# A change to a kernel

A Trainium2 kernel in raw Bass for eight cores. Each change is traced through the code before it is run; then its result is given, and at the end why.

## The inputs

The reference program's inputs, by name, type and shape, before any split over the cores:

~~~text
L0_attn_hidden_states: float32 [8, 2048, 1024]
L0_attn_Wq: float32 [256, 1024]
L0_attn_Wk: float32 [256, 1024]
L0_attn_Wv: float32 [1024, 1024]
L0_attn_Wo: float32 [1024, 1024]
L0_attn_g_weight: float32 [64]
L0_ffn_W1: float32 [4096, 1024]
L0_ffn_b1: float32 [4096]
L0_ffn_W2: float32 [1024, 4096]
L0_ffn_b2: float32 [1024]
~~~

## The kernel

This version passes the check below. Parts that the changes do not touch are left out, as marked.

~~~python
import contextlib
import math
import numpy as np
import concourse.bass as bass
import concourse.mybir as mybir
from concourse.bass_utils import run_bass_kernel_spmd
F32 = mybir.dt.float32
BF16 = mybir.dt.bfloat16
AF = mybir.ActivationFunctionType
ALU = mybir.AluOpType
AX = mybir.AxisListType.X
T = 2048
D = 1024
E = 64
FF = 4096
NT = 16
KD = 8
NI = 32
NJ = 32
SC = 1.0 / math.sqrt(32.0)
BI = 4.0 / math.sqrt(32.0)
KB = 1024
SBUF_BASE = 16512
EMPTIED_BY = {"q": "D", "k": "D", "qk": "D", "qg": "A", "qv": "A", "s": "A",
              "vk": "A", "v": "A", "kx": "A", "q2": "A", "vv": "A", "v1": "A", "t": "A",
              "wo": "D", "th": "D"}
TH_SLOT = 26
TH2_J = 20
def ln_tiles(i):
    if i == 0:
        return (5,)
    if i == 1:
        return (6, 7)
    return (i + 6,) if i <= 9 else ()
def turned_first(i):
    return (i + 4,) if i in (1, 2) else (i + 5,) if 3 <= i <= 10 else ()
def turned_late(i):
    return {0: (4,), 2: (7,)}.get(i, ())
def own_unit(n):
    if 16 <= n < 28:
        return ("kx", n)
    return ("v", n) if n % 16 == 15 else ("vk", n)
def side_unit(i):
    B, ph = i // 4, i % 4
    if i < 16:
        base = 16 + 4 * (B - 1)
        if ph == 2:
            return ("qk", B + 1)
        if ph == 3:
            return ("qv" if B else "qg", B + 1)
        if B:
            return (("vv", base), ("v1", base + 2))[ph]
    elif B < 7 and ph in (1, 2):
        return (("qk", "qg")[ph - 1], B + 1)
    return None
def side_value(B):
    return 16 + 4 * (B - 2) + 3
def value_unit(n):
    if not 16 <= n < 28:
        return own_unit(n)
    m, r = divmod(n - 16, 4)
    return (("vv", n), ("vv", n - 1), ("v1", n), ("qv", m + 2))[r]
def square_unit(B):
    return ("qv" if 2 <= B <= 4 else "qg", B)
N_FIRST = 18
N_SETUP = 27
def unit_table():
    order = [("q", 0), ("k", 0), ("qg", 0)]
    for i in range(NI):
        order += [("s", i)]
        if i == 0:
            order += [("vk", 0)]
        order += [("t", t) for t in turned_first(i)]
        if i + 1 < NI:
            order += [own_unit(i + 1)]
            if (i + 1) % 16:
                order += [("q2", i + 1)]
        order += [("t", t) for t in turned_late(i)]
        if i >= 19:
            order += [("wo", i - 3)]
        if side_unit(i) is not None:
            order += [side_unit(i)]
        if i == TH_SLOT:
            order += [("th", 0)]
    return order + [("wo", 29), ("wo", 30), ("wo", 31)]
UNITS = unit_table()
UID = {u: n for n, u in enumerate(UNITS)}
A_DONE = []
D_DONE = []
# ... lines 90 to 92 left out
PAIR_NO = [(n - UID[("s", 31)]) % 2 for n in range(len(UNITS))]
# ... lines 94 to 97 left out
LAST_ON_PAIR = [max([m for m in range(n) if PAIR_NO[m] == PAIR_NO[n]], default=None)
                for n in range(len(UNITS))]
LOADS = [("a1", n) for n in range(16)] + [("t1", n) for n in range(13)]
LOADS += [("t2", 0), ("t1", 13), ("t2", 1), ("t1", 14), ("t2", 2), ("t1", 15)]
LOADS += [("t2", n) for n in range(3, 16)]
LID = {x: n for n, x in enumerate(LOADS)}
STG = [n % 2 for n in range(len(LOADS))]
STG[LID[("t2", 14)]] = 1
STG[LID[("t2", 15)]] = 1
ORD = [STG[:n + 1].count(STG[n]) for n in range(len(LOADS))]
Q_BEFORE = {("a1", 2): 3, ("a1", 6): 4, ("a1", 9): 5, ("a1", 13): 6, ("t1", 1): 7}
T_PE = 4
A1_DVE = list(range(10, 16))
A1_ACT = list(range(16, 26))
def updates(i):
    return i + 1 if i < 15 else i
def pair_of(g):
    if g < 4:
        return ("SS", "ST", "ST", "W")[g]
    return ("SS", "ST", "W", "Y")[g % 4]
def build_program():
    nc = bass.Bass("TRN2", target_bir_lowering=False)
    x_d = nc.dram_tensor("x", [T, D], F32, kind="ExternalInput").ap()
    wqk_d = nc.dram_tensor("wqk", [2, 128, KD, 256], F32, kind="ExternalInput").ap()
    wv_d = nc.dram_tensor("wv", [2, KD, 128, 512], F32, kind="ExternalInput").ap()
    wo_d = nc.dram_tensor("wo", [KD, 2, 128, 512], F32, kind="ExternalInput").ap()
    g_d = nc.dram_tensor("g128", [128, 1], F32, kind="ExternalInput").ap()
    w1_d = nc.dram_tensor("w1r", [16, 4, 128, 512], F32, kind="ExternalInput").ap()
    b1_d = nc.dram_tensor("b1r", [128, 32], F32, kind="ExternalInput").ap()
    w2_d = nc.dram_tensor("w2r", [16, 4, 128, 512], F32, kind="ExternalInput").ap()
    b2_d = nc.dram_tensor("b2r", [1, D], F32, kind="ExternalInput").ap()
    out_d = nc.dram_tensor("out", [T, D], F32, kind="ExternalOutput").ap()
    res_scr = nc.dram_tensor("res_scr", [T, D], F32, kind="Internal").ap()
    def at(name, shape, dt, off_kb):
        return nc.alloc_sbuf_tensor_at(name, shape, dt,
                                       offset=SBUF_BASE + int(off_kb * KB))
# ... lines 134 to 155 left out
    ident = at("ident", [128, 128], BF16, 196.25)
    hio = at("hio", [128, 8], F32, 48.25)
    htmp = at("htmp", [128, 8], F32, 48.5)
    hmask = at("hmask", [128, 8], F32, 48.75)
    wo = at("wo_sb", [128, KD, D], BF16, 100)
    yT = at("yT", [128, NT, KD, 128], BF16, 116)
    qblk = at("qblk", [128, 2, 8, 512], BF16, 148)
    qkT = at("qkT", [128, 2, 2, 512], BF16, 164)
# ... lines 164 to 169 left out
    qf1 = at("qf1", [128, 2, 2, 512], BF16, 185)
    st0 = at("st0", [128, 512], BF16, 189)
    st1 = at("st1", [128, 2, 256], BF16, 190)
    ysq = at("ysq", [128, 512], BF16, 191)
    ytm = at("ytm", [128, 2, 512], BF16, 192)
    L0 = at("L0", [128, 8, 8, 16], BF16, 194)
    L1 = at("L1", [128, 8, 8], BF16, 196)
    KX = at("KX", [128, 8, 64], BF16, 196.5)
    tril = at("tril", [128, 128], BF16, 197.5)
    tril05 = at("tril05", [128, 128], BF16, 197.75)
    tio = at("tio", [128, 8, 16], F32, 198)
    Ix = at("Ix", [128, 8, 25], BF16, 198.5)
    Bh = at("Bh", [128, 8], F32, 199)
    mio = at("mio", [128, 2, 4], F32, 199.25)
    mtmp = at("mtmp", [128, 4], F32, 199.5)
    m1 = at("m1", [128, 2, 4], F32, 199.75)
    C_G, C_EPS, C_BI, C_Z, C_O, C_J = 0, 1, 2, 3, 4, 12
    C_S1, C_S2, C_TH, C_T1, C_T1N, C_T2, C_T2N = 5, 6, 7, 8, 9, 10, 11
    C_A1, C_A2 = 16, 32
    C_B1 = 48
    C_ST = 80
    C_MV = 104
    C_SD = 108
    C_RC = 110
    C_SS = 112
    C_SR = 128
    C_RI = 144
    C_ONES = 256
    def cc(col, n=1):
        return consts[:, col:col + n]
    nc.const_aps.register(F32, 0.0, cc(C_Z))
    nc.const_aps.register(F32, 1.0, cc(C_O))
    pSS = nc.alloc_psum_tensor("pSS", [128, 1024], F32)
    pST = nc.alloc_psum_tensor("pST", [128, 1024], F32)
    pY = nc.alloc_psum_tensor("pY", [128, 1024], F32)
    pW = nc.alloc_psum_tensor("pW", [128, 1024], F32)
    PAIR = {"SS": pSS, "ST": pST, "Y": pY, "W": pW}
    def out_bank(n):
        t = (pSS, pSS, pST, pST, pW, pW, pY, pY)[n % 8]
        return t[:, 512 * (n % 2):512 * (n % 2) + 512]
    def bank(key, half=0):
        t = (pSS, pW, pY)[PAIR_NO[UID[key]]]
        return t[:, 512 * half:512 * half + 512]
    def banks(key):
        return (pSS, pW, pY)[PAIR_NO[UID[key]]][:]
    ctx = contextlib.ExitStack()
    def S(name):
        return ctx.enter_context(nc.semaphore(name))
    class Ring:
        def __init__(self, name, k):
            self.s = [S(f"{name}{n}") for n in range(k)]
        def inc(self, dma, i):
            dma.then_inc(self.s[i % len(self.s)], 16)
        def wait_done(self, e, i):
            e.wait_ge(self.s[i % len(self.s)], 16 * (i // len(self.s) + 1))
    dC = S("dC"); dB2 = S("dB2"); dX = Ring("dX", 4); dA2 = Ring("dA2", 2)
    dQK = [S("dQK0"), S("dQK1")]; dV0 = [S("dV0a"), S("dV0b")]; dV1 = [S("dV1a"), S("dV1b")]; dWO = S("dWO")
    dQS = S("dQS"); dQP = S("dQP"); dQR = S("dQR"); dYT = Ring("dYT", 2); dXS = Ring("dXS", 2)
    dRS = Ring("dRS", 2); dRL = Ring("dRL", 2); dO = Ring("dO", 2)
    dL = [S("dL0"), S("dL1")]
    sIO = S("sIO"); sMS = S("sMS"); sSU = S("sSU")
    sLB = S("sLB"); sLA = S("sLA"); sLS = S("sLS"); sLR = S("sLR"); sXN = S("sXN")
    pWU = S("pWU"); pYD = S("pYD"); pU = S("pU"); pH = S("pH")
    pTH = S("pTH"); pO = S("pO"); pT = S("pT")
    aT = S("aT"); aW = S("aW"); aYS = S("aYS"); aRS = S("aRS"); aS0 = S("aS0")
    sA1 = S("sA1"); sA1D = S("sA1D"); sA2 = S("sA2"); aG = S("aG")
    dQM = S("dQM"); dMK = S("dMK"); dW = S("dW"); dKF = S("dKF"); dRD = S("dRD"); dRC = S("dRC")
    dNM = S("dNM"); dS1 = S("dS1"); sTR = S("sTR"); sTH = S("sTH"); sTC = S("sTC")
    sWOG = S("sWOG"); sT1 = S("sT1"); sT2 = S("sT2"); sTA = S("sTA")
    dRB = S("dRB"); dRX = S("dRX"); dOE = S("dOE")
    def load_done(e, key):
        n = LID[key]
        e.wait_ge(dL[STG[n]], 16 * ORD[n])
    def unit_filled(e, key):
        e.wait_ge(pWU, UID[key] + 1)
    def unit_emptied(e, key):
        if EMPTIED_BY[key[0]] == "A":
            e.wait_ge(aW, A_DONE[UID[key]])
        else:
            e.wait_ge(dW, D_DONE[UID[key]])
    def bank_free(e, key):
        m = LAST_ON_PAIR[UID[key]]
        if m is not None:
            unit_emptied(e, UNITS[m])
    def q_ready(e, B):
        unit_emptied(e, ("qk" if B else "q", B))
    def k_ready(e, B):
        unit_emptied(e, ("qk" if B else "k", B))
    TURN = (pW, pSS, pST, pY)
    def turned(e, t):
        if t < T_PE:
            e.wait_ge(aT, t + 1)
        else:
            unit_emptied(e, ("t", t))
    def values(n):
        return v2[:, n - 16, :] if 16 <= n < 28 else vk[:, n % 2, 0:512]
    def q_block(e, B, heads, done):
        q_ready(e, B)
        for h in heads:
            e.dma_start(out=qblk[16 * h:16 * h + 16, B % 2, h, :],
                        in_=qkT[16 * h:16 * h + 16, B % 2, 0, :]).then_inc(done, 16)
    def sync_stream(e):
        def x_in(t):
            dX.inc(e.dma_start(out=xr[:, t % 4, :],
                               in_=x_d[t * 128:(t + 1) * 128, :]), t)
        def x_next(t):
            e.wait_ge(sXN, t + 1)
            if t == 0:
                e.wait_ge(dQK[0], 16)
            elif t <= 2:
                e.wait_ge(dV0[t - 1], 16)
            if t + 4 < NT:
                x_in(t + 4)
        for t in range(4):
            x_in(t)
        e.dma_start(out=cc(C_G), in_=g_d).then_inc(dC, 16)
        e.dma_start(out=consts[:, C_B1:C_B1 + 32], in_=b1_d).then_inc(dC, 16)
        def q_raw(B):
            q_ready(e, B)
            for g in range(2):
                e.dma_start(out=qf1[64:128, B % 2, g, :],
                            in_=qkT[64 * g:64 * g + 64, B % 2, 0, :]).then_inc(dQR, 16)
        def y_out(i):
            e.wait_ge(dNM, i + 1)
            if i >= 2:
                dYT.wait_done(e, i - 2)
            dYT.inc(e.dma_start(
                out=yT[:, i % 16, 4 * (i // 16):4 * (i // 16) + 4, :],
                in_=ytm[:, i % 2, :].rearrange("p (b i) -> p b i", b=4, i=128),
                transpose=True), i)
        def res_out(c):
            unit_emptied(e, ("wo", 16 + c))
            dRS.inc(e.dma_start(out=res_scr[c * 128:(c + 1) * 128, :],
                                in_=rst[:, c % 2, :]), c)
        for t in range(3):
            x_next(t)
        e.wait_ge(sMS, 4)
        q_raw(0)
        for t in (3, 4):
            x_next(t)
        for i in range(NI):
            if i >= 1:
                y_out(i - 1)
            for t in ln_tiles(i):
                x_next(t)
            if side_unit(i) is not None and side_unit(i)[0] == "qk":
                q_block(e, i // 4 + 1, range(4), dQS)
                q_raw(i // 4 + 1)
            if i >= 19:
                res_out(i - 19)
        y_out(31)
        dYT.wait_done(e, 31)
        for n in range(16):
            if n < 3:
# ... lines 324 to 329 left out
        def res_in(n):
            t, dh = (n % 16), n // 16
            if n >= 2:
                e.wait_ge(dOE, n - 1)
            dRL.inc(e.dma_start(out=res[:, n % 2, :],
                                in_=res_scr[t * 128:(t + 1) * 128,
                                            dh * 512:(dh + 1) * 512]), n)
            if n >= 2:
                e.wait_ge(dRX, n - 1)
            dXS.inc(e.dma_start(out=xs[:, n % 2, :],
                                in_=x_d[t * 128:(t + 1) * 128,
                                        dh * 512:(dh + 1) * 512]), n)
        def final_out(n):
            t, dh = (n % 16), n // 16
            e.wait_ge(dOE, n + 1)
            dO.inc(e.dma_start(out=out_d[t * 128:(t + 1) * 128,
                                         dh * 512:(dh + 1) * 512],
                               in_=osb[:, n % 2, :]), n)
# ... lines 348 to 359 left out
    def gp_stream(e):
# ... lines 361 to 364 left out
               allow_small_or_imprecise_dtypes=True).then_inc(sIO, 1)
        e.iota(mio[:, 0, :], [[-8, 4]], base=0, channel_multiplier=1,
               allow_small_or_imprecise_dtypes=True).then_inc(sIO, 1)
        e.iota(mio[:, 1, :], [[-16, 4]], base=-64, channel_multiplier=1,
               allow_small_or_imprecise_dtypes=True).then_inc(sIO, 1)
        e.wait_ge(sSU, N_FIRST)
        e.memset(m1[:], 0.0).then_inc(sMS, 1)
        e.memset(kf1[:].rearrange("p a g t -> p (a g t)"), 1.0).then_inc(sMS, 1)
        e.memset(qf1[:].rearrange("p a g t -> p (a g t)"), 1.0).then_inc(sMS, 1)
        e.memset(qblk[:, 1, :, :].rearrange("p h t -> p (h t)").bitcast(F32),
                 0.0).then_inc(sMS, 1)
        for t in range(3):
            dX.wait_done(e, t)
        e.dma_start(out=wqk[:, 0, :, :], in_=wqk_d[0]).then_inc(dQK[0], 16)
# ... lines 379 to 383 left out
        def slot(i):
            e.wait_ge(dMK, i + 1)
        for n in range(2):
            slot(n)
            e.dma_start(out=wv[:, 1, 4 * n:4 * n + 4, :],
                        in_=wv_d[1, 4 * n:4 * n + 4].rearrange("k p f -> p k f")
                        ).then_inc(dV1[n], 16)
        q_block(e, 1, range(4, 8), dQP)
        for n, i in enumerate((3, 4, 5, 7)):
            if i == 7:
                q_block(e, 2, range(4, 8), dQP)
            slot(i)
            e.dma_start(
                out=wo[:, 2 * n:2 * n + 2, :].rearrange("p k (h f) -> p (k h) f",
# ... lines 398 to 401 left out
        e.dma_start(out=wqk[:, 1, :, :], in_=wqk_d[1]).then_inc(dQK[1], 16)
        e.dma_start(out=b2bc[:], in_=b2_d.broadcast_to([128, D])).then_inc(dB2, 16)
        for n, (kind, u) in enumerate(LOADS):
            if (kind, u) in Q_BEFORE:
                q_block(e, Q_BEFORE[(kind, u)], range(4, 8), dQP)
            before = [m for m in range(n) if STG[m] == STG[n]]
            if before:
                was, wu = LOADS[before[-1]]
# ... lines 410 to 413 left out
                else:
                    e.wait_ge({"t1": sT1, "t2": sT2}[was], wu + 1)
            src = w1_d[u] if kind in ("a1", "t1") else w2_d[u]
            e.dma_start(out=stg[:, STG[n], :].rearrange("p (m f) -> p m f", m=4, f=512),
                        in_=src.rearrange("m p f -> p m f")).then_inc(dL[STG[n]], 16)
    def vec_stream(e):
        su = [0]
        def pub(ins):
            su[0] += 1
            ins.then_inc(sSU, 1)
        def fence():
            e.wait_ge(sSU, su[0])
        def ln_a(t):
            dX.wait_done(e, t)
            s6 = C_ST + 12 * (t % 2)
            e.bn_stats(cc(s6, 6), xr[:, t % 4, 0:512]).then_inc(sLB, 1)
            e.bn_stats(cc(s6 + 6, 6), xr[:, t % 4, 512:1024]).then_inc(sLB, 1)
            e.wait_ge(sLB, 2 * t + 2)
            e.bn_aggr(cc(C_MV + 2 * (t % 2), 2), cc(s6, 12)).then_inc(sLA, 1)
        def ln_b(t):
            e.wait_ge(sLS, t + 1)
            e.reciprocal(cc(C_RC + t % 2), cc(C_SD + t % 2)).then_inc(sLR, 1)
            if t >= T_PE + 2:
                unit_filled(e, ("t", t - 2))
            elif t >= 2:
                e.wait_ge(pT, t - 1)
            e.wait_ge(sLR, t + 1)
            e.tensor_scalar(xn_tm[:, t % 2, :], xr[:, t % 4, :],
                            cc(C_MV + 2 * (t % 2)), cc(C_RC + t % 2),
                            ALU.subtract, ALU.mult).then_inc(sXN, 1)
        pub(e.memset(cc(C_EPS), 1e-5))
        pub(e.memset(cc(C_BI), BI))
# ... lines 446 to 464 left out
        pub(e.tensor_tensor(L0[:, :, 1:8, :],
                            Ix[:, :, 0:16].unsqueeze(2).broadcast_to([128, 8, 7, 16]),
                            window, ALU.add))
        pub(e.tensor_tensor(L1[:], Ix[:, :, 0:8], Ix[:, :, 8:16], ALU.add))
        pub(e.tensor_copy(KX[:, :, 0:24], Ix[:, :, 0:24]))
        pub(e.tensor_copy(KX[:, :, 24:48], Ix[:, :, 1:25]))
        fence()
# ... lines 472 to 482 left out
        ln_b(3)
        e.wait_ge(sIO, 4)
        e.wait_ge(sMS, 1)
        pub(e.tensor_scalar(mtmp[0:32], mio[0:32, 0, :], 0.0, 1.0 / 32, ALU.is_ge,
                            ALU.mult))
        pub(e.tensor_scalar(mtmp[32:64], mio[32:64, 0, :], 32.0, 1.0 / 32, ALU.is_ge,
                            ALU.mult))
        pub(e.tensor_scalar(mtmp[64:128], mio[64:128, 1, :], 0.0, 0.25, ALU.is_ge,
                            ALU.mult))
        fence()
        pub(e.scalar_tensor_tensor(m1[0:32, 0, :], mio[0:32, 0, :], 7.0, mtmp[0:32],
                                   ALU.is_le, ALU.mult))
        pub(e.scalar_tensor_tensor(m1[32:64, 1, :], mio[32:64, 0, :], 39.0,
                                   mtmp[32:64], ALU.is_le, ALU.mult))
        pub(e.scalar_tensor_tensor(
            m1[64:128, :, :], mio[64:128, 1, :].unsqueeze(1).broadcast_to([64, 2, 4]),
            15.0, mtmp[64:128].unsqueeze(1).broadcast_to([64, 2, 4]), ALU.is_le,
            ALU.mult))
        pub(e.memset(m1[32:33, 0, :], 1.0))
        pub(e.memset(m1[0:1, 1, :], 1.0))
        pub(e.tensor_scalar(tril05[:], t2, 0.0, 0.5, ALU.is_ge, ALU.mult))
        assert su[0] == N_SETUP
        def empty_first(kind, half):
            unit_filled(e, (kind, 0))
            e.tensor_copy(qkT[:, 0, half, :], bank((kind, 0))).then_inc(dW, 1)
        def empty_qk(B):
            unit_filled(e, ("qk", B))
            e.tensor_copy(qkT[:, B % 2, :, :].rearrange("p a t -> p (a t)"),
                          banks(("qk", B))).then_inc(dW, 1)
        def features_k(i):
            b = i % 2
            unit_emptied(e, own_unit(i))
            kx = vk[:, b, 512:1024].rearrange("p (h f) -> p h f", h=8, f=64)
            k16 = kx[:, :, 0:16]
            p0 = list(k16.ap[0])
            e.tensor_tensor(kf0[:, b, :, 0, :], k16, kx[:, :, 48:64], ALU.mult)
            e.tensor_tensor(
                kf0[:, b, :, 2:8:2, :],
                bass.AP(k16.tensor, k16.offset, [p0, [64, 8], [0, 3], [1, 16]]),
                bass.AP(k16.tensor, k16.offset + 2, [p0, [64, 8], [2, 3], [1, 16]]),
                ALU.mult)
            e.tensor_tensor(
                kf0[:, b, :, 1:8:2, :],
                bass.AP(k16.tensor, k16.offset, [p0, [64, 8], [0, 4], [1, 16]]),
                bass.AP(k16.tensor, k16.offset + 24, [p0, [64, 8], [2, 4], [1, 16]]),
                ALU.mult)
            o1 = kf1[:, b, :, :]
            q1 = list(o1.ap[0])
            e.tensor_tensor(
                bass.AP(o1.tensor, o1.offset, [q1, [160, 2], [8, 4], [1, 8]]),
                bass.AP(k16.tensor, k16.offset, [p0, [256, 2], [64, 4], [1, 8]]),
                bass.AP(k16.tensor, k16.offset + 8, [p0, [256, 2], [64, 4], [1, 8]]),
                ALU.mult)
            e.tensor_copy(
                bass.AP(o1.tensor, o1.offset + 64, [q1, [128, 2], [16, 4], [1, 16]]),
                bass.AP(k16.tensor, k16.offset, [p0, [256, 2], [64, 4], [1, 16]])
            ).then_inc(dKF, 1)
        def rms_and_scale(i):
            b = i % 2
            e.wait_ge(aRS, i + 1)
            ri = cc(C_RI + 8 * b, 8)
            e.reciprocal(ri, cc(C_SR + 8 * b, 8)).then_inc(dRC, 1)
            if i >= 2:
                dYT.wait_done(e, i - 2)
            e.wait_ge(dRC, i + 1)
            e.tensor_tensor(
                ytm[:, b, :].rearrange("p (h f) -> p h f", h=8, f=E),
                pY[:, 512 * b:512 * b + 512].rearrange("p (h f) -> p h f", h=8, f=E),
                ri.unsqueeze(2).broadcast_to([128, 8, E]), ALU.mult).then_inc(dNM, 1)
        def empty_wo(i):
            c = i - 16
            unit_filled(e, ("wo", i))
            if c >= 2:
                dRS.wait_done(e, c - 2)
            e.tensor_copy(rst[:, c % 2, :], banks(("wo", i))).then_inc(dW, 1)
        def abs_sum(key, col):
            load_done(e, key)
            e.tensor_reduce(cc(col), stg[:, STG[LID[key]], :], AX, ALU.add,
                            apply_absolute_value=True).then_inc(sA1D, 1)
        def abs_sum2(n):
            dA2.wait_done(e, n)
            e.tensor_reduce(cc(C_A2 + n), stg2[:, n % 2, :], AX, ALU.add,
                            apply_absolute_value=True).then_inc(sA2, 1)
        def threshold(src, n, col):
            e.tensor_scalar(cc(C_TH), src, 1.0 / (FF * D), 1e-8, ALU.mult,
                            ALU.max).then_inc(sTH, 1)
            e.wait_ge(sTH, n + 1)
            e.tensor_scalar(cc(col), cc(C_TH), 0.5, None, ALU.mult).then_inc(sTC, 1)
            e.tensor_scalar(cc(col + 1), cc(C_TH), -0.5, None,
                            ALU.mult).then_inc(sTC, 1)
            e.wait_ge(sTC, 2 * n + 2)
        tern = [0]
        def ternary(dst, key, col, done, part=slice(0, 2048)):
            load_done(e, key)
            src = stg[:, STG[LID[key]], part]
            dst = dst[:, part]
            e.tensor_single_scalar(dst, src, cc(col + 1), ALU.is_lt).then_inc(sTA, 1)
            tern[0] += 1
            e.wait_ge(sTA, tern[0])
            last = e.scalar_tensor_tensor(dst, src, cc(col), dst, ALU.is_gt,
                                          ALU.subtract)
            if part.stop == 2048:
                last.then_inc(done, 1)
        def ternary1(u, part=slice(0, 2048)):
            if u >= 3:
                e.wait_ge(pH, 4 * (u - 2))
            s = (2 * u) % 6
            ternary(w1t[:, s:s + 2, :, :].rearrange("p s k f -> p (s k f)"),
                    ("t1", u), C_T1, sT1, part)
        def ternary2(u):
            if u == 0:
                for c in (14, 15):
                    dRS.wait_done(e, c)
            if u >= 4:
                e.wait_ge(pH, {4: 56, 5: 60}.get(u, 64))
            if u >= 14:
                e.wait_ge(pO, 16)
            ternary(w2t[u][:].rearrange("p j f -> p (j f)"), ("t2", u), C_T2, sT2)
        empty_first("q", 0)
        q_ready(e, 0)
        for h in range(8):
            e.tensor_scalar(qblk[:, 0, h, :], qkT[:, 0, 0, :], hmask[:, h:h + 1], None,
                            ALU.mult).then_inc(dQM, 1)
        empty_first("k", 1)
        ln_a(4)
        e.wait_ge(sMS, 2)
        for i in range(NI):
            B = i // 4
            b = i % 2
            unit_emptied(e, ("s", i))
            e.tensor_tensor(Am[:, b, :, :], Am[:, b, :, :],
                            tril[:].unsqueeze(1).broadcast_to([128, 8, 128]),
                            ALU.mult).then_inc(dMK, 1)
            if i == 0:
                ln_b(4)
# ... lines 618 to 626 left out
            if i % 16 < 15:
                e.wait_ge(pU, updates(i))
                e.tensor_tensor(
                    st1[:].rearrange("p g (j f) -> p g j f", j=4, f=E),
                    pST[:, 512:1024].rearrange("p (g j f) -> p g j f", g=2, j=4, f=E),
                    m1[:].unsqueeze(3).broadcast_to([128, 2, 4, E]),
                    ALU.mult).then_inc(dS1, 1)
            if i >= 19:
                empty_wo(i - 3)
            if side_unit(i) is not None and side_unit(i)[0] == "qk":
                empty_qk(B + 1)
            if i in A1_DVE:
                n = A1_DVE.index(i)
                abs_sum(("a1", n), C_A1 + n)
            e.wait_ge(aYS, i + 1)
            e.tensor_reduce(cc(C_SS + 8 * b, 8),
                            ysq[:].rearrange("p (h f) -> p h f", h=8, f=E),
                            AX, ALU.add).then_inc(dRD, 1)
            for t in ln_tiles(i)[1:]:
                ln_a(t)
                ln_b(t)
            if i in (16, 17):
                e.wait_ge(dWO, 64)
                e.wait_ge(dC, 32)
                for k in range(4 * (i - 16), 4 * (i - 16) + 4):
                    e.tensor_scalar(wo[:, k, :], wo[:, k, :], cc(C_G), None,
                                    ALU.mult).then_inc(sWOG, 1)
            if i == TH_SLOT - 1:
                e.wait_ge(sA1, len(A1_ACT))
                e.wait_ge(sA1D, len(A1_DVE))
                e.tensor_reduce(cc(C_S1), cc(C_A1, 16), AX, ALU.add).then_inc(sTR, 1)
            if i == TH_SLOT:
                unit_filled(e, ("th", 0))
                e.tensor_copy(cc(C_S1), bank(("th", 0))[:, 0:1]).then_inc(dW, 1)
                unit_emptied(e, ("th", 0))
                threshold(cc(C_S1), 0, C_T1)
# ... lines 663 to 707 left out
    def sca_stream(e):
        e.wait_ge(sSU, 4)
        e.activation(cc(C_J), cc(C_Z), AF.Sqrt)
        def ln_sqrt(t):
            e.wait_ge(sLA, t + 1)
            e.activation(cc(C_SD + t % 2), cc(C_MV + 2 * (t % 2) + 1), AF.Sqrt,
                         bias=cc(C_EPS)).then_inc(sLS, 1)
        def empty_own(n):
            key = own_unit(n)
            unit_filled(e, key)
            if key[0] == "vk":
                ins = e.copy(vk[:, n % 2, :], banks(key))
            elif key[0] == "v":
                ins = e.copy(vk[:, n % 2, 0:512], bank(key))
            else:
                ins = e.copy(vk[:, n % 2, 512:1024], bank(key))
            ins.then_inc(aW, 1)
        def empty_turned(t):
            unit_filled(e, ("t", t))
            e.copy(xnT[:, t, :, :].rearrange("p k f -> p (k f)"),
                   banks(("t", t))).then_inc(aW, 1)
        def features_q(n):
            unit_filled(e, ("q2", n))
            e.activation(qf0[:, n % 2, :, :].rearrange("p h f -> p (h f)"),
                         banks(("q2", n)), AF.Square).then_inc(aW, 1)
        def empty_side(key):
            kind, n = key
# ... lines 735 to 738 left out
            elif kind == "v1":
                ins = e.copy(v2[:, n - 16, :], bank(key))
            else:
                e.activation(qf1[0:32, n % 2, 0, :], bank(key)[0:32, :], AF.Square)
                ins = e.activation(qf1[32:64, n % 2, 1, :], bank(key)[32:64, :],
                                   AF.Square)
                if kind == "qv":
                    ins = e.copy(values(side_value(n)), bank(key, 1))
            ins.then_inc(aW, 1)
        def rms_sqrt(i):
            e.wait_ge(dRD, i + 1)
            e.activation(cc(C_SR + 8 * (i % 2), 8), cc(C_SS + 8 * (i % 2), 8), AF.Sqrt,
                         scale=1.0 / E, bias=cc(C_EPS)).then_inc(aRS, 1)
        def abs_sum(key, col, done):
            load_done(e, key)
            buf = stg[:, STG[LID[key]], :]
            e.activation(buf, buf, AF.Abs, accum_out=cc(col)).then_inc(done, 1)
        def turn_out(t):
            e.wait_ge(pT, t + 1)
            e.copy(xnT[:, t, :, :].rearrange("p k f -> p (k f)"),
                   TURN[t][:]).then_inc(aT, 1)
# ... lines 760 to 763 left out
        turn_out(3)
        e.wait_ge(sMS, 3)
        empty_side(("qg", 0))
        for i in range(NI):
# ... lines 768 to 808 left out
    def ten_stream(e):
        def proj_q_or_k(dst, B, o):
            hf, t0 = B // 4, 4 * (B % 4)
            for kd in range(KD):
                mm = e.matmul(dst, wqk[:, hf, kd, o:o + 128],
                              xnT[:, t0:t0 + 4, kd, :],
                              start=(kd == 0), stop=(kd == KD - 1))
            return mm
        def proj_v(dst, n):
            hf, c = n // 16, n % 16
            for sem in (dV0, dV1)[hf]:
                e.wait_ge(sem, 16)
            turned(e, c)
            for kd in range(KD):
                mm = e.matmul(dst, xnT[:, c, kd, :], wv[:, hf, kd, :],
                              start=(kd == 0), stop=(kd == KD - 1))
            return mm
        def own(n):
            key = own_unit(n)
            B, c4 = n // 4, n % 4
            bank_free(e, key)
            if key[0] != "kx":
                mm = proj_v(bank(key), n)
            if key[0] != "v":
                k_ready(e, B)
                mm = e.matmul(bank(key, 1 if key[0] == "vk" else 0),
                              qkT[:, B % 2, 1, 128 * c4:128 * c4 + 128],
                              KX[:].rearrange("p h f -> p (h f)"),
                              start=True, stop=True)
            mm.then_inc(pWU, 1)
        def spread_q(n):
            key = ("q2", n)
            B, c4 = n // 4, n % 4
            bank_free(e, key)
            q_ready(e, B)
            for h in range(8):
                mm = e.matmul(banks(key)[:, 128 * h:128 * h + 128],
                              L0[:, h, :, :].rearrange("p o i -> p (o i)"),
                              qkT[:, B % 2, 0, 128 * c4:128 * c4 + 128],
                              start=True, stop=True)
            mm.then_inc(pWU, 1)
        def turn(dst, t):
            e.wait_ge(sXN, t + 1)
            for kd in range(KD):
                mm = e.matmul(dst[:, 128 * kd:128 * kd + 128],
                              xn_tm[:, t % 2, 128 * kd:128 * kd + 128], ident[:],
                              start=True, stop=True)
            return mm
        def turn_unit(t):
            bank_free(e, ("t", t))
            turn(banks(("t", t)), t).then_inc(pWU, 1)
        def first(kind, o):
            key = (kind, 0)
            if kind == "q":
                e.wait_ge(dQK[0], 16)
                for t in range(4):
                    turned(e, t)
            proj_q_or_k(bank(key), 0, o).then_inc(pWU, 1)
        def side(key):
            kind, n = key
            bank_free(e, key)
            if kind == "qk":
                if n == 4:
                    e.wait_ge(dQK[1], 16)
                for t in range(4 * (n % 4), 4 * (n % 4) + 4):
                    turned(e, t)
                proj_q_or_k(bank(key, 0), n, 0)
                mm = proj_q_or_k(bank(key, 1), n, 128)
            elif kind == "vv":
                proj_v(bank(key, 0), n)
                mm = proj_v(bank(key, 1), n + 1)
            elif kind == "v1":
                mm = proj_v(bank(key), n)
            else:
                q_ready(e, n)
                mm = e.matmul(bank(key)[0:64, :], L1[:].rearrange("p h i -> p (h i)"),
                              qkT[:, n % 2, 0, :], start=True, stop=True)
                if kind == "qv":
                    mm = proj_v(bank(key, 1), side_value(n))
            mm.then_inc(pWU, 1)
        def scores(i):
            B, c4 = i // 4, i % 4
            key = ("s", i)
            bank_free(e, key)
            if c4 == 0:
                if B == 0:
                    e.wait_ge(dQM, 8)
                else:
                    e.wait_ge(dQS, 64 * B)
                    e.wait_ge(dQP, 64 * B)
                k_ready(e, B)
            for n in range(2):
                mm = e.matmul(bank(key, n),
# ... lines 902 to 906 left out
        def y_before(i):
            b, B, c4 = i % 2, i // 4, i % 4
            yb = pY[:, 512 * b:512 * b + 512]
            if i >= 2:
                e.wait_ge(dNM, i - 1)
            unit_emptied(e, value_unit(i))
            e.matmul(yb, tril05[:], values(i), start=True, stop=False,
                     skip_group_check=True)
            if i % 16 == 0:
                return
            unit_emptied(e, ("q2", i))
            if c4 == 0 or i % 16 == 1:
                unit_emptied(e, square_unit(B))
                e.wait_ge(dQR, 32 * (B + 1))
            e.wait_ge(aS0, updates(i - 1))
            e.wait_ge(dS1, updates(i - 1))
            for g in range(2):
                e.matmul(yb[:, 256 * g:256 * g + 256],
                         qf1[:, B % 2, g, 128 * c4:128 * c4 + 128],
                         st1[:, g, :], start=False, stop=False,
                         skip_group_check=True)
            for h in range(8):
                e.matmul(yb[:, E * h:E * h + E], qf0[:, b, h, :],
                         st0[:, E * h:E * h + E], start=False, stop=False,
                         skip_group_check=True)
        def y_within(i):
            b = i % 2
            yb = pY[:, 512 * b:512 * b + 512]
            e.wait_ge(dMK, i + 1)
            for h in range(8):
                mm = e.matmul(yb[:, E * h:E * h + E], Am[:, b, h, :],
                              values(i)[:, E * h:E * h + E], start=False, stop=True,
                              skip_group_check=True)
            mm.then_inc(pYD, 1)
        def update(i):
            b = i % 2
            first = i % 16 == 0
            e.wait_ge(dKF, updates(i))
            for h in range(8):
                e.matmul(pST[:, E * h:E * h + E],
# ... lines 947 to 955 left out
        def proj_out(i):
# ... lines 957 to 962 left out
            else:
                bank_free(e, key)
            dYT.wait_done(e, i)
            e.wait_ge(sWOG, KD)
            for dh in range(2):
# ... lines 968 to 971 left out
            mm.then_inc(pWU, 1)
        e.wait_ge(sSU, N_FIRST)
        for t in range(T_PE):
            turn(TURN[t][:], t).then_inc(pT, 1)
# ... lines 976 to 978 left out
        for i in range(NI):
            more = i + 1 < NI
            scores(i)
            if i == 0:
                own(0)
                own(1)
                e.wait_ge(sSU, N_SETUP)
            for t in turned_first(i):
                turn_unit(t)
            y_before(i)
            if more and i:
                own(i + 1)
            if i % 16 < 15:
# ... lines 992 to 1006 left out
        def up(j):
            e.wait_ge(sT1, j // 2 + 1)
            for p in range(2):
# ... lines 1010 to 1016 left out
                elif g >= 5:
                    e.wait_ge(aG, g - (2 if g < 7 else 3))
                ps = PAIR[pair_of(g)]
                if j == TH2_J and p == 0:
# ... lines 1021 to 1039 left out
        def down_free(n):
            if n < 8:
                e.wait_ge(aG, 61 + n // 2)
            else:
                e.wait_ge(dOE, n - 7)
        def down(n, j):
            t, dh = n % 16, n // 16
            return e.matmul(out_bank(n), hT[:, j, 128 * t:128 * t + 128],
                            w2t[8 * dh + j // 4][:, j % 4, :],
                            start=(j == 0), stop=(j == NJ - 1))
# ... lines 1050 to 1073 left out
def kernel(L0_attn_hidden_states, L0_attn_Wq, L0_attn_Wk, L0_attn_Wv,
           L0_attn_Wo, L0_attn_g_weight, L0_ffn_W1, L0_ffn_b1, L0_ffn_W2,
           L0_ffn_b2):
    def f32(a):
        return np.asarray(a, dtype=np.float32)
    def packed(a):
        return np.ascontiguousarray(a)
# ... lines 1081 to 1086 left out
    g128 = packed(np.tile(f32(L0_attn_g_weight), 2).reshape(128, 1))
# ... lines 1088 to 1104 left out
~~~

## The check

Each version is built for the chip and then run in the instruction-level simulator with its race detector on. The run must end, and the outputs must be finite and agree with the reference within bounds. A version can fail by a data race, a semaphore race, a deadlock, NaN or inf, wrong values, a read of memory that it has not written, or a refusal by the build. The simulator fills memory that was never written with NaN and refuses most reads of bytes that still belong to an earlier tile. The race detector takes semaphore waits and drains, with what follows from them, as order. Queue order serves between TensorE's matmuls and transposes, except in the row-tile case below; on another engine it does not order a compute instruction's write after an earlier compute instruction's read, whatever the distance. It also counts as data races, when nothing orders them, two engines on one PSUM bank and 32-partition quadrant, reads included; two matmuls from different row tiles of one tiling mode into one bank and quadrant; and two Pool instructions in which different Q7 cores both read or both write the same 16 partitions, the cores being counted from each operand's start partition. A wait on an engine's compute instruction covers its earlier compute instructions. Most reads of SBUF or PSUM bytes last written under another tensor's name are refused, padding included.

## Change 1, to the kernel above

~~~diff
--- before.py
+++ after.py
@@ -62,8 +62,8 @@
     return (("vv", n), ("vv", n - 1), ("v1", n), ("qv", m + 2))[r]
 def square_unit(B):
     return ("qv" if 2 <= B <= 4 else "qg", B)
-N_FIRST = 18
-N_SETUP = 27
+N_FIRST = 19
+N_SETUP = 30
 def unit_table():
     order = [("q", 0), ("k", 0), ("qg", 0)]
     for i in range(NI):
@@ -105,7 +105,6 @@
 STG[LID[("t2", 14)]] = 1
 STG[LID[("t2", 15)]] = 1
 ORD = [STG[:n + 1].count(STG[n]) for n in range(len(LOADS))]
-Q_BEFORE = {("a1", 2): 3, ("a1", 6): 4, ("a1", 9): 5, ("a1", 13): 6, ("t1", 1): 7}
 T_PE = 4
 A1_DVE = list(range(10, 16))
 A1_ACT = list(range(16, 26))
@@ -173,7 +172,7 @@
     ysq = at("ysq", [128, 512], BF16, 191)
     ytm = at("ytm", [128, 2, 512], BF16, 192)
     L0 = at("L0", [128, 8, 8, 16], BF16, 194)
-    L1 = at("L1", [128, 8, 8], BF16, 196)
+    L1 = at("L1", [128, 2, 4, 8], BF16, 196)
     KX = at("KX", [128, 8, 64], BF16, 196.5)
     tril = at("tril", [128, 128], BF16, 197.5)
     tril05 = at("tril05", [128, 128], BF16, 197.75)
@@ -181,7 +180,7 @@
     Ix = at("Ix", [128, 8, 25], BF16, 198.5)
     Bh = at("Bh", [128, 8], F32, 199)
     mio = at("mio", [128, 2, 4], F32, 199.25)
-    mtmp = at("mtmp", [128, 4], F32, 199.5)
+    mtmp = at("mtmp", [128, 2, 4], F32, 199.5)
     m1 = at("m1", [128, 2, 4], F32, 199.75)
     C_G, C_EPS, C_BI, C_Z, C_O, C_J = 0, 1, 2, 3, 4, 12
     C_S1, C_S2, C_TH, C_T1, C_T1N, C_T2, C_T2N = 5, 6, 7, 8, 9, 10, 11
@@ -224,7 +223,7 @@
             e.wait_ge(self.s[i % len(self.s)], 16 * (i // len(self.s) + 1))
     dC = S("dC"); dB2 = S("dB2"); dX = Ring("dX", 4); dA2 = Ring("dA2", 2)
     dQK = [S("dQK0"), S("dQK1")]; dV0 = [S("dV0a"), S("dV0b")]; dV1 = [S("dV1a"), S("dV1b")]; dWO = S("dWO")
-    dQS = S("dQS"); dQP = S("dQP"); dQR = S("dQR"); dYT = Ring("dYT", 2); dXS = Ring("dXS", 2)
+    dYT = Ring("dYT", 2); dXS = Ring("dXS", 2)
     dRS = Ring("dRS", 2); dRL = Ring("dRL", 2); dO = Ring("dO", 2)
     dL = [S("dL0"), S("dL1")]
     sIO = S("sIO"); sMS = S("sMS"); sSU = S("sSU")
@@ -233,7 +232,7 @@
     pTH = S("pTH"); pO = S("pO"); pT = S("pT")
     aT = S("aT"); aW = S("aW"); aYS = S("aYS"); aRS = S("aRS"); aS0 = S("aS0")
     sA1 = S("sA1"); sA1D = S("sA1D"); sA2 = S("sA2"); aG = S("aG")
-    dQM = S("dQM"); dMK = S("dMK"); dW = S("dW"); dKF = S("dKF"); dRD = S("dRD"); dRC = S("dRC")
+    dQM = S("dQM"); dQR = S("dQR"); dMK = S("dMK"); dW = S("dW"); dKF = S("dKF"); dRD = S("dRD"); dRC = S("dRC")
     dNM = S("dNM"); dS1 = S("dS1"); sTR = S("sTR"); sTH = S("sTH"); sTC = S("sTC")
     sWOG = S("sWOG"); sT1 = S("sT1"); sT2 = S("sT2"); sTA = S("sTA")
     dRB = S("dRB"); dRX = S("dRX"); dOE = S("dOE")
@@ -263,11 +262,6 @@
             unit_emptied(e, ("t", t))
     def values(n):
         return v2[:, n - 16, :] if 16 <= n < 28 else vk[:, n % 2, 0:512]
-    def q_block(e, B, heads, done):
-        q_ready(e, B)
-        for h in heads:
-            e.dma_start(out=qblk[16 * h:16 * h + 16, B % 2, h, :],
-                        in_=qkT[16 * h:16 * h + 16, B % 2, 0, :]).then_inc(done, 16)
     def sync_stream(e):
         def x_in(t):
             dX.inc(e.dma_start(out=xr[:, t % 4, :],
@@ -284,11 +278,6 @@
             x_in(t)
         e.dma_start(out=cc(C_G), in_=g_d).then_inc(dC, 16)
         e.dma_start(out=consts[:, C_B1:C_B1 + 32], in_=b1_d).then_inc(dC, 16)
-        def q_raw(B):
-            q_ready(e, B)
-            for g in range(2):
-                e.dma_start(out=qf1[64:128, B % 2, g, :],
-                            in_=qkT[64 * g:64 * g + 64, B % 2, 0, :]).then_inc(dQR, 16)
         def y_out(i):
             e.wait_ge(dNM, i + 1)
             if i >= 2:
@@ -301,20 +290,13 @@
             unit_emptied(e, ("wo", 16 + c))
             dRS.inc(e.dma_start(out=res_scr[c * 128:(c + 1) * 128, :],
                                 in_=rst[:, c % 2, :]), c)
-        for t in range(3):
-            x_next(t)
-        e.wait_ge(sMS, 4)
-        q_raw(0)
-        for t in (3, 4):
+        for t in range(5):
             x_next(t)
         for i in range(NI):
             if i >= 1:
                 y_out(i - 1)
             for t in ln_tiles(i):
                 x_next(t)
-            if side_unit(i) is not None and side_unit(i)[0] == "qk":
-                q_block(e, i // 4 + 1, range(4), dQS)
-                q_raw(i // 4 + 1)
             if i >= 19:
                 res_out(i - 19)
         y_out(31)
@@ -365,14 +347,12 @@
                allow_small_or_imprecise_dtypes=True).then_inc(sIO, 1)
         e.iota(mio[:, 0, :], [[-8, 4]], base=0, channel_multiplier=1,
                allow_small_or_imprecise_dtypes=True).then_inc(sIO, 1)
-        e.iota(mio[:, 1, :], [[-16, 4]], base=-64, channel_multiplier=1,
+        e.iota(mio[:, 1, :], [[-16, 4]], base=0, channel_multiplier=1,
                allow_small_or_imprecise_dtypes=True).then_inc(sIO, 1)
         e.wait_ge(sSU, N_FIRST)
         e.memset(m1[:], 0.0).then_inc(sMS, 1)
         e.memset(kf1[:].rearrange("p a g t -> p (a g t)"), 1.0).then_inc(sMS, 1)
         e.memset(qf1[:].rearrange("p a g t -> p (a g t)"), 1.0).then_inc(sMS, 1)
-        e.memset(qblk[:, 1, :, :].rearrange("p h t -> p (h t)").bitcast(F32),
-                 0.0).then_inc(sMS, 1)
         for t in range(3):
             dX.wait_done(e, t)
         e.dma_start(out=wqk[:, 0, :, :], in_=wqk_d[0]).then_inc(dQK[0], 16)
@@ -388,10 +368,7 @@
             e.dma_start(out=wv[:, 1, 4 * n:4 * n + 4, :],
                         in_=wv_d[1, 4 * n:4 * n + 4].rearrange("k p f -> p k f")
                         ).then_inc(dV1[n], 16)
-        q_block(e, 1, range(4, 8), dQP)
-        for n, i in enumerate((3, 4, 5, 7)):
-            if i == 7:
-                q_block(e, 2, range(4, 8), dQP)
+        for n, i in enumerate((3, 4, 5, 6)):
             slot(i)
             e.dma_start(
                 out=wo[:, 2 * n:2 * n + 2, :].rearrange("p k (h f) -> p (k h) f",
@@ -402,8 +379,6 @@
         e.dma_start(out=wqk[:, 1, :, :], in_=wqk_d[1]).then_inc(dQK[1], 16)
         e.dma_start(out=b2bc[:], in_=b2_d.broadcast_to([128, D])).then_inc(dB2, 16)
         for n, (kind, u) in enumerate(LOADS):
-            if (kind, u) in Q_BEFORE:
-                q_block(e, Q_BEFORE[(kind, u)], range(4, 8), dQP)
             before = [m for m in range(n) if STG[m] == STG[n]]
             if before:
                 was, wu = LOADS[before[-1]]
@@ -465,7 +440,10 @@
         pub(e.tensor_tensor(L0[:, :, 1:8, :],
                             Ix[:, :, 0:16].unsqueeze(2).broadcast_to([128, 8, 7, 16]),
                             window, ALU.add))
-        pub(e.tensor_tensor(L1[:], Ix[:, :, 0:8], Ix[:, :, 8:16], ALU.add))
+        for g in range(2):
+            heads = slice(4 - 4 * g, 8 - 4 * g)
+            pub(e.tensor_tensor(L1[:, g, :, :], Ix[:, heads, 0:8], Ix[:, heads, 8:16],
+                                ALU.add))
         pub(e.tensor_copy(KX[:, :, 0:24], Ix[:, :, 0:24]))
         pub(e.tensor_copy(KX[:, :, 24:48], Ix[:, :, 1:25]))
         fence()
@@ -483,22 +461,24 @@
         ln_b(3)
         e.wait_ge(sIO, 4)
         e.wait_ge(sMS, 1)
-        pub(e.tensor_scalar(mtmp[0:32], mio[0:32, 0, :], 0.0, 1.0 / 32, ALU.is_ge,
+        pub(e.tensor_scalar(mtmp[0:64, 0, :], mio[0:64, 1, :], 0.0, 0.25, ALU.is_ge,
                             ALU.mult))
-        pub(e.tensor_scalar(mtmp[32:64], mio[32:64, 0, :], 32.0, 1.0 / 32, ALU.is_ge,
-                            ALU.mult))
-        pub(e.tensor_scalar(mtmp[64:128], mio[64:128, 1, :], 0.0, 0.25, ALU.is_ge,
-                            ALU.mult))
+        pub(e.tensor_scalar(mtmp[64:96, 0, :], mio[64:96, 0, :], 64.0, 1.0 / 32,
+                            ALU.is_ge, ALU.mult))
+        pub(e.tensor_scalar(mtmp[32:64, 1, :], mio[32:64, 0, :], 32.0, 1.0 / 32,
+                            ALU.is_ge, ALU.mult))
+        pub(e.tensor_scalar(mtmp[64:128, 1, :], mio[64:128, 1, :], 64.0, 0.25,
+                            ALU.is_ge, ALU.mult))
         fence()
-        pub(e.scalar_tensor_tensor(m1[0:32, 0, :], mio[0:32, 0, :], 7.0, mtmp[0:32],
-                                   ALU.is_le, ALU.mult))
+        pub(e.scalar_tensor_tensor(m1[0:64, 0, :], mio[0:64, 1, :], 15.0,
+                                   mtmp[0:64, 0, :], ALU.is_le, ALU.mult))
+        pub(e.scalar_tensor_tensor(m1[64:96, 0, :], mio[64:96, 0, :], 71.0,
+                                   mtmp[64:96, 0, :], ALU.is_le, ALU.mult))
         pub(e.scalar_tensor_tensor(m1[32:64, 1, :], mio[32:64, 0, :], 39.0,
-                                   mtmp[32:64], ALU.is_le, ALU.mult))
-        pub(e.scalar_tensor_tensor(
-            m1[64:128, :, :], mio[64:128, 1, :].unsqueeze(1).broadcast_to([64, 2, 4]),
-            15.0, mtmp[64:128].unsqueeze(1).broadcast_to([64, 2, 4]), ALU.is_le,
-            ALU.mult))
-        pub(e.memset(m1[32:33, 0, :], 1.0))
+                                   mtmp[32:64, 1, :], ALU.is_le, ALU.mult))
+        pub(e.scalar_tensor_tensor(m1[64:128, 1, :], mio[64:128, 1, :], 79.0,
+                                   mtmp[64:128, 1, :], ALU.is_le, ALU.mult))
+        pub(e.memset(m1[96:97, 0, :], 1.0))
         pub(e.memset(m1[0:1, 1, :], 1.0))
         pub(e.tensor_scalar(tril05[:], t2, 0.0, 0.5, ALU.is_ge, ALU.mult))
         assert su[0] == N_SETUP
@@ -509,6 +489,15 @@
             unit_filled(e, ("qk", B))
             e.tensor_copy(qkT[:, B % 2, :, :].rearrange("p a t -> p (a t)"),
                           banks(("qk", B))).then_inc(dW, 1)
+        def block_q(B):
+            q_ready(e, B)
+            for h in range(8):
+                e.tensor_scalar(qblk[:, B % 2, h, :], qkT[:, B % 2, 0, :],
+                                hmask[:, h:h + 1], None, ALU.mult).then_inc(dQM, 1)
+        def raw_q(B):
+            for g in range(2):
+                e.tensor_copy(qf1[64 * g:64 * g + 64, B % 2, g, :],
+                              qkT[64 * g:64 * g + 64, B % 2, 0, :]).then_inc(dQR, 1)
         def features_k(i):
             b = i % 2
             unit_emptied(e, own_unit(i))
@@ -529,12 +518,12 @@
             o1 = kf1[:, b, :, :]
             q1 = list(o1.ap[0])
             e.tensor_tensor(
-                bass.AP(o1.tensor, o1.offset, [q1, [160, 2], [8, 4], [1, 8]]),
+                bass.AP(o1.tensor, o1.offset + 64, [q1, [96, 2], [8, 4], [1, 8]]),
                 bass.AP(k16.tensor, k16.offset, [p0, [256, 2], [64, 4], [1, 8]]),
                 bass.AP(k16.tensor, k16.offset + 8, [p0, [256, 2], [64, 4], [1, 8]]),
                 ALU.mult)
             e.tensor_copy(
-                bass.AP(o1.tensor, o1.offset + 64, [q1, [128, 2], [16, 4], [1, 16]]),
+                bass.AP(o1.tensor, o1.offset, [q1, [192, 2], [16, 4], [1, 16]]),
                 bass.AP(k16.tensor, k16.offset, [p0, [256, 2], [64, 4], [1, 16]])
             ).then_inc(dKF, 1)
         def rms_and_scale(i):
@@ -599,13 +588,11 @@
                 e.wait_ge(pO, 16)
             ternary(w2t[u][:].rearrange("p j f -> p (j f)"), ("t2", u), C_T2, sT2)
         empty_first("q", 0)
-        q_ready(e, 0)
-        for h in range(8):
-            e.tensor_scalar(qblk[:, 0, h, :], qkT[:, 0, 0, :], hmask[:, h:h + 1], None,
-                            ALU.mult).then_inc(dQM, 1)
+        block_q(0)
         empty_first("k", 1)
         ln_a(4)
-        e.wait_ge(sMS, 2)
+        e.wait_ge(sMS, 3)
+        raw_q(0)
         for i in range(NI):
             B = i // 4
             b = i % 2
@@ -635,6 +622,8 @@
                 empty_wo(i - 3)
             if side_unit(i) is not None and side_unit(i)[0] == "qk":
                 empty_qk(B + 1)
+                block_q(B + 1)
+                raw_q(B + 1)
             if i in A1_DVE:
                 n = A1_DVE.index(i)
                 abs_sum(("a1", n), C_A1 + n)
@@ -739,7 +728,7 @@
             elif kind == "v1":
                 ins = e.copy(v2[:, n - 16, :], bank(key))
             else:
-                e.activation(qf1[0:32, n % 2, 0, :], bank(key)[0:32, :], AF.Square)
+                e.activation(qf1[64:96, n % 2, 0, :], bank(key)[64:96, :], AF.Square)
                 ins = e.activation(qf1[32:64, n % 2, 1, :], bank(key)[32:64, :],
                                    AF.Square)
                 if kind == "qv":
@@ -881,7 +870,8 @@
                 mm = proj_v(bank(key), n)
             else:
                 q_ready(e, n)
-                mm = e.matmul(bank(key)[0:64, :], L1[:].rearrange("p h i -> p (h i)"),
+                mm = e.matmul(bank(key)[32:96, :],
+                              L1[:].rearrange("p g h i -> p (g h i)"),
                               qkT[:, n % 2, 0, :], start=True, stop=True)
                 if kind == "qv":
                     mm = proj_v(bank(key, 1), side_value(n))
@@ -891,11 +881,7 @@
             key = ("s", i)
             bank_free(e, key)
             if c4 == 0:
-                if B == 0:
-                    e.wait_ge(dQM, 8)
-                else:
-                    e.wait_ge(dQS, 64 * B)
-                    e.wait_ge(dQP, 64 * B)
+                e.wait_ge(dQM, 8 * (B + 1))
                 k_ready(e, B)
             for n in range(2):
                 mm = e.matmul(bank(key, n),
@@ -917,7 +903,7 @@
             unit_emptied(e, ("q2", i))
             if c4 == 0 or i % 16 == 1:
                 unit_emptied(e, square_unit(B))
-                e.wait_ge(dQR, 32 * (B + 1))
+                e.wait_ge(dQR, 2 * (B + 1))
             e.wait_ge(aS0, updates(i - 1))
             e.wait_ge(dS1, updates(i - 1))
             for g in range(2):
@@ -983,9 +969,9 @@
                 own(0)
                 own(1)
                 e.wait_ge(sSU, N_SETUP)
+            y_before(i)
             for t in turned_first(i):
                 turn_unit(t)
-            y_before(i)
             if more and i:
                 own(i + 1)
             if i % 16 < 15:
~~~

### Trace

1. Hunks in order.
- `N_FIRST` 18→19, `N_SETUP` 27→30; `Q_BEFORE` is deleted.
- `L1` becomes [128,2,4,8], still 128 B per partition. `mtmp` becomes [128,2,4], 32 B.
- `dQS` and `dQP` go; `dQR` becomes a compute semaphore. `q_block` and `q_raw` (DMAs) go, with their `sMS>=4` wait.
- Pool: the `mio[:,1,:]` base changes from -64 to 0, the `qblk[:,1]` memset goes, and the last `wo` load moves from slot 7 to slot 6.
- Vector: `L1` is built in two halves, the masks are rewritten, and `block_q`/`raw_q` are added. The `kf1` column offsets change.
- Scalar: the group 0 square moves from partitions 0:32 to 64:96.
- Tensor: the square matmul output moves from `[0:64]` to `[32:96]`, the waits in `scores` and `y_before` change, and `y_before` moves ahead of `turn_unit`.

2. Do the setup counts agree? One `L1` pub becomes two, so 18+1=19. After that point the old code has 3+3+2+1=9 pubs. The new code has 4 `tensor_scalar`, 4 `scalar_tensor_tensor`, 2 memsets and `tril05`, which is 11, and 19+11=30. The assert holds.

3. Is the Q layout consistent? `raw_q` writes group 0 to partitions 0:64 (heads 0-3, 16 rows each) and group 1 to 64:128 (heads 4-7). `L1[:,0]` takes heads 4-7 and `L1[:,1]` takes heads 0-3. With the output at 32:96, heads 4-7 land on 32:64 and heads 0-3 on 64:96. The two activations read and write exactly those, into groups 1 and 0. Rows 96:128 of group 0 and 0:32 of group 1 keep the memset 1.0.

4. Does `kf1` match? Squares: offset 64 gives group 0 columns 64-95, and 64+96=160=128+32 gives group 1 columns 32-63. Raw: 0 gives columns 0-63, and 192=128+64 gives columns 64-127 of group 1. Both match step 3.

5. Do the masks match? Group 0 raw: p-16j in 0..15 on 0:64, weight 0.25. Group 0 squares: p-8j in 64..71 on 64:96, weight 1/32. Group 1: 32..39 on 32:64 and 64..79 on 64:128. The constants are rows 96 (group 0) and 0 (group 1). In each `scalar_tensor_tensor` both SBUF inputs start in the same quadrant. `fence()` stands between `mtmp` writes and reads, and `m1` waits on `sMS>=1`. Values close.

6. Is `qblk[:,1]` still fully written? `block_q(B)` multiplies all 128 partitions by `hmask` for each of 8 heads, so the removed memset is not needed. `scores` waits `dQM >= 8*(B+1)`: 8 for B=0, 16 for B=1, 64 for B=7. One engine makes the increments, in the same order as the blocks.

7. Are the new Vector writes ordered after old readers? For block 2, `block_q(2)` in slot 6 overwrites `qblk[:,0]`, last read by `scores(3)`. Slot 6 starts with `unit_emptied(("s",6))`, which follows Scalar's wait on the later `scores(6)`. The same chain covers `qf1[:,0]`, read last by `y_before(3)`. The TensorE increments complete in program order.

8. `empty_qk(2)` overwrites `qkT[:,0]`, which Vector itself read in `block_q(0)` and `raw_q(0)`. Queue order does not serve there. `scores(0)` waits `dQM>=8` and `y_before(1)` waits `dQR>=2`; both come back through unit ("s",6). For a middle block, `y_before(4)` waits `dQR>=4` before slot 10's `empty_qk(3)`. Block 4 skips the wait at i=16, but i=17 waits `2*5=10`, before slot 22's `empty_qk(6)`. Closed.

9. Is `raw_q` ordered after the Pool memset of `qf1`? Vector now waits `sMS>=3`, and `qf1` is the third increment. The Scalar squares also have `e.wait_ge(sMS, 3)`. No printed line still waits for 4. Raw and square regions are disjoint: 0:64 against 64:96 in group 0, 64:128 against 32:64 in group 1.

10. Can the new place of `y_before` deadlock? It needs `dS1` of slot i-1. In slot 1 Vector's `ln_b(7)` needs ("t",5), turned in TensorE trip 1 after `y_before(1)`, which needs only slot 0's `dS1`. For i=3, slot 2's `ln_b(8)` needs ("t",6), turned in trip 2. For i=10, slot 9's `ln_b(15)` needs ("t",13), turned in trip 8. No cycle appears in the printed lines, and unit order on TensorE is unchanged.

11. The `wo` load at slot 6 lands at 112..116 KiB. What lay below earlier is declared in omitted lines, so an overlap cannot be tested. The move fits the removal of `q_block(e, 2, ...)`, which had needed slot 6's `empty_qk`.

12. Is each new operand legal by partitions? Vector and Scalar accesses use 0:128, 0:64, 64:96, 32:64, 64:128, 96:97 and 0:1. None begins at 32 and runs past 64. The exception is on TensorE:
`e.matmul(bank(key)[32:96, :], L1..., qkT[:, n % 2, 0, :], ...)`.
The stationary operand has 2·4·8=64 columns, so the output spans 64 partitions from 32.

13. What column tile is that? The Trainium skill, in its TensorE page, takes the column position from the output's start partition, 0/32/64/96. Its advanced details page names tilings of the array as 64×64 (4 tiles) or 32×32 (16 tiles). Sixty-four columns do not fit a 32-wide tile. A 64-wide tile in a grid of four begins at column 0 or 64, so one at 32 straddles two tiles. A 128-wide tile begins at 0. The old `[0:64]` output fits a 64-wide tile at 0; the new one fits none of these tilings. The page does not state the refusal in words, so some doubt remains, but the first such matmul is `side(("qg",0))` or its equivalent in the setup, present in every build.

14. Weighing. Layout, counts, waits and reuse in steps 2-10 close. The hidden layout under `wo` is a small residue. The straddling matmul output at 32:96 is independent of schedule and would be met while the program is built, before any race or value could show. The forecast is a refusal of that operand; if the builder accepts 32-aligned strips of any width, the version should pass.

Verdict before the run: the build refuses it (chance of passing: 24 in 100).

### Result

The version was refused by the build.

~~~text
AssertionError: Matmult output 0 (pW) accesses 64 partitions starting at partition 32; an SBUF/PSUM operand of a non-DMA instruction must start at partition 0 (up to 128 partitions), 64 (up to 64) or 32 or 96 (up to 32)
  line 1082, in kernel: nc = build_program()
  line 1055, in build_program: block.tensor(ten_stream)
  line 964, in ten_stream: side(("qg", 0))
  line 873, in side: mm = e.matmul(bank(key)[32:96, :],
~~~

## Trying a fix

Steps 12 and 13 found it: `bank(key)[32:96, :]` in `side(("qg", 0))` is the message's output of 64 partitions at partition 32, where at most 32 may start. Each half of `L1` needs its own 32-partition output; the Scalar reads at 32:64 and 64:96 then stay valid.

~~~diff
--- before.py
+++ after.py
@@ -871,7 +871,8 @@
             else:
                 q_ready(e, n)
-                mm = e.matmul(bank(key)[32:96, :],
-                              L1[:].rearrange("p g h i -> p (g h i)"),
-                              qkT[:, n % 2, 0, :], start=True, stop=True)
+                for g in range(2):
+                    mm = e.matmul(bank(key)[32 + 32 * g:64 + 32 * g, :],
+                                  L1[:, g, :, :].rearrange("p h i -> p (h i)"),
+                                  qkT[:, n % 2, 0, :], start=True, stop=True)
                 if kind == "qv":
                     mm = proj_v(bank(key, 1), side_value(n))
~~~

The outputs become 32:64 and 64:96, both legal, with the same rows as before. Each `start=True` clears only its own quadrant, both matmuls use all 128 rows, and the one `pWU` increment stays on the last, so the count holds. The new risk, two column tiles in one bank, is small. More weight lies on what the refusal hid: the earlier `wo` load over unprinted buffers and the moved `y_before`. Chance of passing: 83 in 100.

The patched version read memory that it had not written, or went out of bounds.

~~~text
RuntimeError: Attempt to read data for sbuf tensor hmask_77 (id: 40) accessed memory that's potentially conflicting with
  - v2_83 (line 131, 
~~~

### A second try, on top of the first

The first fault is gone: the build accepts both 32-partition outputs, and a fault it hid now shows. The message, cut after `line 131,`, says that a read of `hmask_77` meets bytes in conflict with `v2_83`. `hmask` lies at 48.75 KiB. Before the change only `block_q(0)`'s predecessor read it, ahead of the loop. The added `block_q(B + 1)` reads it in slots 2, 6, 10 and on to 26, while Scalar fills `v2` from unit `("vv", 16)` of slot 4 on; `v2`, whose offset is left out, must cover those bytes. `hio` and `htmp` likely serve the setup alone. A repair needs 32 bytes that live through slot 26. `L1` takes 128 bytes from 196 KiB and `ident` starts at 196.25, so 196.125 is free among the printed tensors, beside `L1`, which is read later still.

~~~diff
--- before.py
+++ after.py
@@ -156,5 +156,5 @@
     hio = at("hio", [128, 8], F32, 48.25)
     htmp = at("htmp", [128, 8], F32, 48.5)
-    hmask = at("hmask", [128, 8], F32, 48.75)
+    hmask = at("hmask", [128, 8], F32, 196.125)
     wo = at("wo_sb", [128, KD, D], BF16, 100)
     yT = at("yT", [128, NT, KD, 128], BF16, 116)
~~~

The 32 bytes end at 196.15625 KiB, clear of `L1` and `ident`, so `v2` no longer overwrites the mask and all eight blocks read the values of the setup. A later tensor over that gap would likely cover `L1` too, which is needed in slot 26's `("qg", 7)` or after. The risks left are an unprinted tensor in the gap and a fault past slot 6, such as the `wo` load's buffer or a missing order. Chance of passing: 80 in 100.

The patched version passed the check.

The run confirms two legal outputs and `hmask` off `v2`'s bytes; it was not run on a chip. Both patches cure their faults for the check and keep the change, at the price of a second square matmul per block. "on to 26" and "live through slot 26" are false: `side_unit` gives `("qk", 7)` in slot 25. `v2`'s extent and the free gap at 196.125 were guesses at left-out lines; the pass bears out the place.

## Why change 1 failed

The deciding rule comes from the build's message: a compute operand's start partition limits its length, and partition 32 leaves room for one quadrant only. The earlier `bank(key)[0:64, :]` started at 0, where any length up to 128 is legal.

The second rule is the check's: most reads of bytes last written under another tensor's name are refused. `hmask` was safe while its one printed reader ran before the loop, ahead of the first `v2` write.

On a chip. The build refuses this version, so no program exists and nothing reaches a chip.

The trace in hindsight. The forecast of a refusal was right. Steps 12 and 13 decided it; they reasoned from tile widths, where the message states a limit on start partition and length.

Step 8 is false in "before slot 22's `empty_qk(6)`": `side_unit(21)` gives `("qk", 6)`, so it is slot 21. The wait of 10 at i=17 still comes first.

Step 6 asked only whether the blocks are fully written. It did not ask whether the bytes of `hmask`, now read until slot 25, stay its own, and that was the second fault. Step 14's "Layout, counts, waits and reuse in steps 2-10 close" was therefore too wide, and its "if the builder accepts 32-aligned strips of any width, the version should pass" is false: the first patch made the outputs legal and the read of `hmask` still failed.

The patched version keeps the new `y_before` order and the slot 6 `wo` load and passes, so the doubts in steps 10 and 11 close for the simulator. Step 7 leaned on the left-out Scalar loop, and the pass bears it out there too.

To carry over. When a change moves a matmul output or any compute operand to a new start partition, check start and length together: 32 or 96 allows at most 32 partitions, 64 at most 64, 0 up to 128. When a change makes a setup tensor be read later, check that no other tensor takes its bytes before the new last read.
